# A change to a kernel

A Trainium2 kernel in raw Bass. Each change is traced through the code before it is run; then its result is given, and at the end why.

## The inputs

From the reference program:

~~~python
kernel_name = 'mk_conv_seq_d1_conv_nchw128_1a1f66'
_drawn_inputs = setup_inputs
def setup_inputs(seed: int = 0):
    np.random.seed(seed)
    _w = jnp.asarray
    def _rec_inputs():
        import jax
        import jax.numpy as jnp
        _gk = jax.random.key(seed)
        x = -0.0003957 + 1 * jax.random.normal(jax.random.fold_in(_gk, 1), (32, 128, 56, 56), jnp.float32)
        return x
    x = _rec_inputs()
    def _L0_conv_setup():
        import jax, jax.numpy as jnp
        import numpy as np
        POOL_K = 8
        THRESH = 0.05
        EPS = 1e-05
        def _round_ste(x):
            return x + jax.lax.stop_gradient(jnp.round(x) - x)
        def _quant_act_uint(x, scale, bits):
            n = 2.0 ** bits - 1.0
            return jnp.clip(_round_ste(x / scale), 0.0, n) * scale
        def _quant_weight_per_oc(w, bits):
            n = 2.0 ** (bits - 1) - 1.0
            s = jnp.max(jnp.abs(w), axis=(1, 2, 3), keepdims=True) / n
            return jnp.clip(_round_ste(w / s), -n, n) * s
        def _conv(x, w):
            return jax.lax.conv_general_dilated(x, w, window_strides=(1, 1), padding=((1, 1), (1, 1)), dimension_numbers=('NCHW', 'OIHW', 'NCHW'))
        def _predictor_mask(x):
            B, C, H, W = x.shape
            pooled = x.reshape(B, C, H // POOL_K, POOL_K, W // POOL_K, POOL_K).mean(axis=(3, 5))
            m = pooled >= THRESH
            m = jnp.repeat(jnp.repeat(m, POOL_K, axis=2), POOL_K, axis=3)
            return jax.lax.stop_gradient(m)
        key = jax.random.key(seed)
        k1, k2, k3 = jax.random.split(key, 3)
        x = jax.random.normal(k1, (32, 128, 56, 56), jnp.float32)
        w_high = jax.random.normal(k2, (128, 128, 3, 3), jnp.float32) * 0.05
        w_low = jax.random.normal(k3, (128, 128, 3, 3), jnp.float32) * 0.05
        return {'x': x, 'w_high': w_high, 'w_low': w_low, 'act_scale_high': jnp.float32(0.02), 'act_scale_low': jnp.float32(0.04)}
    _L0_conv_all = _L0_conv_setup()
    _L0_conv_in = {k: v for k, v in _L0_conv_all.items() if k in ('w_high', 'w_low', 'act_scale_high', 'act_scale_low', )}
    del _L0_conv_all
    return {
        "x": x,
        "L0_conv_w_high": _L0_conv_in["w_high"],
        "L0_conv_w_low": _L0_conv_in["w_low"],
        "L0_conv_act_scale_high": _L0_conv_in["act_scale_high"],
        "L0_conv_act_scale_low": _L0_conv_in["act_scale_low"],
    }
def setup_inputs(seed=0):
    import zlib
    import numpy as np
    out = dict(_drawn_inputs(seed))
    spreads = {}
    factors = {}
    for name, (base, spread) in spreads.items():
        noise = np.random.default_rng([zlib.crc32(name.encode()), seed]).standard_normal(out[name].shape)
        drawn = base * np.exp(spread * noise) if base else spread * noise
        out[name] = jnp.asarray(drawn.astype(out[name].dtype))
    for name, factor in factors.items():
        out[name] = (out[name] * factor).astype(out[name].dtype)
    return out
~~~

## The kernel

This version passes the check below.

~~~python
from contextlib import ExitStack
import concourse.bass as bass
from concourse import mybir
ALU = mybir.AluOpType
ACT = mybir.ActivationFunctionType
AX = mybir.AxisListType
F32 = mybir.dt.float32
BF16 = mybir.dt.bfloat16
I16 = mybir.dt.int16
POOL = 8
THRESH = 0.05
EPS = 1e-5
TAPS = 9
BITS = {"h": (8, 8), "l": (4, 4)}
def conv_program(nc, x, w_high, w_low, scale_high, scale_low, y):
    B, C, H, W = x.shape
    OC = w_high.shape[0]
    P = 128
    assert C == P and OC == P and H % POOL == 0 and W % POOL == 0 and B % 2 == 0
    BY, BX = H // POOL, W // POOL
    HW = H * W
    ROWS = POOL
    NB = H // ROWS
    N = ROWS * W
    assert N <= 512
    PITCH = W + 2
    PLANE = (H + 2) * PITCH + 4
    PAIRS = 4
    HALF = 4
    xd = x.rearrange("b c h w -> b c (h w)")
    yd = y.rearrange("b c h w -> b c (h w)")
    with ExitStack() as ctx:
        def sb(name, shape, dt):
            return ctx.enter_context(nc.sbuf_tensor(name, shape, dt))
        def sem(name):
            return ctx.enter_context(nc.semaphore(name))
        psum = ctx.enter_context(nc.psum_tensor("psum", [P, 2 * PAIRS, 512], F32))
        xbuf = [sb(f"xbuf{p}", [P, HW], F32) for p in range(2)]
        ybuf = [sb(f"ybuf{p}", [P, HW], F32) for p in range(2)]
        rounded = {k: sb(f"rounded_{k}", [P, HW], I16) for k in "hl"}
        clipped = {k: sb(f"clipped_{k}", [P, HW], BF16) for k in "hl"}
        plane = {k: [sb(f"plane_{k}{p}", [P, PLANE], BF16) for p in range(2)] for k in "hl"}
        pooled = sb("pooled", [P, BY, BX], F32)
        mask = {k: sb(f"mask_{k}", [P, BY, W], BF16) for k in "hl"}
        wraw = {k: sb(f"wraw_{k}", [P, C, TAPS], F32) for k in "hl"}
        wint = {k: sb(f"wint_{k}", [P, C, TAPS], I16) for k in "hl"}
        wq = {k: sb(f"wq_{k}", [P, TAPS, C], BF16) for k in "hl"}
        wT = {k: sb(f"wT_{k}", [P, TAPS, OC], BF16) for k in "hl"}
        ident = sb("ident", [P, P], BF16)
        act_scale = {k: sb(f"act_scale_{k}", [P, 1], F32) for k in "hl"}
        inv_act = {k: sb(f"inv_act_{k}", [P, 1], F32) for k in "hl"}
        eps_int = {k: sb(f"eps_int_{k}", [P, 1], I16) for k in "hl"}
        q_eps = {k: sb(f"q_eps_{k}", [P, 1], F32) for k in "hl"}
        neg_q_eps = {k: sb(f"neg_q_eps_{k}", [P, 1], F32) for k in "hl"}
        w_scale = {k: sb(f"w_scale_{k}", [P, 1], F32) for k in "hl"}
        w_inv = {k: sb(f"w_inv_{k}", [P, 1], F32) for k in "hl"}
        w_sum = {k: sb(f"w_sum_{k}", [P, 1], F32) for k in "hl"}
        out_scale = {k: sb(f"out_scale_{k}", [P, 1], F32) for k in "hl"}
        bias_part = {k: sb(f"bias_part_{k}", [P, 1], F32) for k in "hl"}
        bias = sb("bias", [P, 1], F32)
        s_scales = sem("scales_loaded")
        s_w = {k: sem(f"w_loaded_{k}") for k in "hl"}
        s_ident = sem("ident_ready")
        s_chain = sem("setup_chain")
        s_setup = sem("setup_done")
        s_wq = {k: sem(f"wq_ready_{k}") for k in "hl"}
        s_wt = {k: sem(f"w_transposed_{k}") for k in "hl"}
        s_wT = {k: sem(f"wT_ready_{k}") for k in "hl"}
        s_x = [sem(f"x_loaded{p}") for p in range(2)]
        s_pooled = sem("x_pooled")
        s_mask = sem("masks_ready")
        s_round = {k: sem(f"rounded_ready_{k}") for k in "hl"}
        s_clip = {k: sem(f"clipped_ready_{k}") for k in "hl"}
        s_plane = {k: sem(f"plane_ready_{k}") for k in "hl"}
        s_high = sem("high_product")
        s_low = sem("low_product")
        s_part = sem("high_scaled")
        s_y = sem("y_ready")
        s_stored = [sem(f"y_stored{p}") for p in range(2)]
        block = ctx.enter_context(nc.Block())
        def inside(k, p):
            return plane[k][p][:, PITCH + 2:PITCH + 2 + H * PITCH].rearrange("p (h w) -> p h w", w=PITCH)[:, :, 0:W]
        def tap(k, p, b, t):
            at = (b * ROWS + t // 3) * PITCH + 1 + t % 3
            return plane[k][p][:, at:at + ROWS * PITCH].rearrange("p (h w) -> p h w", w=PITCH)[:, :, 0:W]
        def first_image(n):
            return isinstance(n, int) and n == 0
        def early(n):
            return isinstance(n, int) and n < 2
        def loaded(i):
            return 16 * i + 16
        def over_images(eng, body):
            body(0, 0, True)
            body(0, 1, True)
            with eng.Fori(1, B // 2 - 1) as i:
                body(i, 0, True)
                body(i, 1, True)
            body(B // 2 - 1, 0, True)
            body(B // 2 - 1, 1, False)
        @block.sync
        def _(sp):
            for k, w in (("h", w_high), ("l", w_low)):
                sp.dma_start(wraw[k][:, :, :].rearrange("p c t -> p (c t)"),
                             w.rearrange("o c a b -> o (c a b)")).then_inc(s_w[k], 16)
            for p in range(2):
                sp.dma_start(xbuf[p][:, :], xd[p, :, :]).then_inc(s_x[p], 16)
            def step(i, p, load):
                n = 2 * i + p
                sp.wait_ge(s_y, n * NB + HALF)
                sp.dma_start(yd[bass.ds(n, 1), :, 0:HALF * N].rearrange("b c n -> (b c) n"),
                             ybuf[p][:, 0:HALF * N]).then_inc(s_stored[p], 16)
                if load:
                    sp.wait_ge(s_pooled, n + 1)
                    sp.wait_ge(s_round["l"], n + 1)
                    sp.dma_start(xbuf[p][:, :], xd[bass.ds(n + 2, 1), :, :].rearrange("b c n -> (b c) n")
                                 ).then_inc(s_x[p], 16)
                sp.wait_ge(s_y, (n + 1) * NB)
                sp.dma_start(yd[bass.ds(n, 1), :, HALF * N:HW].rearrange("b c n -> (b c) n"),
                             ybuf[p][:, HALF * N:HW]).then_inc(s_stored[p], 16)
            with sp.Fori(0, B // 2 - 1) as i:
                step(i, 0, True)
                step(i, 1, True)
            step(B // 2 - 1, 0, False)
            step(B // 2 - 1, 1, False)
            for p in range(2):
                sp.wait_ge(s_stored[p], 32 * (B // 2))
        @block.gpsimd
        def _(pool):
            nc.gpsimd.memset(ident[:, :], 0.0).then_inc(s_ident, 1)
            pool.wait_ge(s_ident, 1)
            nc.gpsimd.affine_select(out=ident[:, :], in_=ident[:, :], compare_op=ALU.not_equal, fill=1.0,
                                    base=0, pattern=[[-1, P]], channel_multiplier=1).then_inc(s_ident, 1)
        @block.tensor
        def _(pe):
            pe.wait_ge(s_ident, 2)
            for n, k in enumerate("hl"):
                pe.wait_ge(s_wq[k], 1)
                for t in range(TAPS):
                    bank = psum[:, 2 * n + t // 8, :].bitcast(BF16)
                    last = nc.tensor.transpose(bank[:, (t % 8) * OC:(t % 8 + 1) * OC], wq[k][:, t, :], ident[:, :])
                last.then_inc(s_wt[k], 1)
            for k in "hl":
                pe.wait_ge(s_wT[k], 2)
            def body(i, p, _):
                n = 2 * i + p
                for b in range(NB):
                    pair = b % PAIRS
                    back = PAIRS if b >= PAIRS else NB - max(c for c in range(NB) if c % PAIRS == pair) + b
                    if b >= PAIRS or not first_image(n):
                        pe.wait_ge(s_y, n * NB + b - back + 1)
                    for k, done in (("h", s_high), ("l", s_low)):
                        if b == 0:
                            pe.wait_ge(s_plane[k], n + 1)
                        for t in range(TAPS):
                            last = nc.tensor.matmul(
                                psum[:, 2 * pair + (k == "l"), 0:N],
                                wT[k][:, t, :], tap(k, p, b, t), start=(t == 0), stop=(t == TAPS - 1))
                        last.then_inc(done, 1)
            over_images(pe, body)
        @block.scalar
        def _(act):
            for k, s in (("h", scale_high), ("l", scale_low)):
                act.dma_start(act_scale[k][:, :], s.to_broadcast([P, 1])).then_inc(s_scales, 16)
            for n, k in enumerate("hl"):
                act.wait_ge(s_wt[k], 1)
                for t0, t1 in ((0, 8), (8, TAPS)):
                    bank = psum[:, 2 * n + t0 // 8, :].bitcast(BF16)
                    nc.scalar.copy(wT[k][:, t0:t1, :], bank[:, 0:(t1 - t0) * OC].rearrange("p (t o) -> p t o", o=OC)
                                   ).then_inc(s_wT[k], 1)
            def quantise(k, i, p):
                act.wait_ge(s_x[p], loaded(i))
                n = 2 * i + p
                if not first_image(n):
                    act.wait_ge(s_clip[k], n)
                nc.scalar.activation(rounded[k][:, :], xbuf[p][:, :], ACT.Relu,
                                     scale=inv_act[k][:, 0:1]).then_inc(s_round[k], 1)
            act.wait_ge(s_setup, 1)
            quantise("h", 0, 0)
            quantise("l", 0, 0)
            def body(i, p, more):
                n = 2 * i + p
                for b in range(NB):
                    if more and b == 1:
                        quantise("h", i + p, 1 - p)
                    if more and b == 3:
                        quantise("l", i + p, 1 - p)
                    if b == 0 and not early(n):
                        act.wait_ge(s_stored[p], 32 * i)
                    act.wait_ge(s_high, n * NB + b + 1)
                    nc.scalar.activation(ybuf[p][:, b * N:(b + 1) * N], psum[:, 2 * (b % PAIRS), 0:N], ACT.Identity,
                                         bias=bias[:, 0:1], scale=out_scale["h"][:, 0:1]).then_inc(s_part, 1)
            over_images(act, body)
        @block.vector
        def _(dve):
            chain = [0]
            def link(ins):
                chain[0] += 1
                ins.then_inc(s_chain, 1)
                dve.wait_ge(s_chain, chain[0])
            dve.wait_ge(s_scales, 32)
            for k in "hl":
                top = 2.0 ** BITS[k][0] - 1.0
                link(nc.vector.reciprocal(inv_act[k][:, :], act_scale[k][:, :]))
                link(nc.vector.tensor_scalar(eps_int[k][:, :], inv_act[k][:, :], EPS, 0.0, ALU.mult, ALU.max))
                link(nc.vector.tensor_scalar(q_eps[k][:, :], eps_int[k][:, :], top, None, ALU.min))
                link(nc.vector.tensor_scalar(neg_q_eps[k][:, :], q_eps[k][:, :], -1.0, None, ALU.mult))
                for p in range(2):
                    link(nc.vector.memset(plane[k][p][:, :], 0.0))
                    link(nc.vector.tensor_scalar(plane[k][p][:, :], plane[k][p][:, :], neg_q_eps[k][:, 0:1], None,
                                                 ALU.add))
            for k in "hl":
                top = 2.0 ** (BITS[k][1] - 1) - 1.0
                dve.wait_ge(s_w[k], 16)
                link(nc.vector.tensor_reduce(w_inv[k][:, :], wraw[k][:, :, :].rearrange("p c t -> p (c t)"), AX.X,
                                             ALU.max, apply_absolute_value=True))
                link(nc.vector.tensor_scalar(w_scale[k][:, :], w_inv[k][:, :], 1.0 / top, None, ALU.mult))
                link(nc.vector.reciprocal(w_inv[k][:, :], w_scale[k][:, :]))
                link(nc.vector.tensor_scalar(wint[k][:, :, :], wraw[k][:, :, :], w_inv[k][:, 0:1], None, ALU.mult))
                nc.vector.tensor_scalar(wq[k][:, :, :].rearrange("p t c -> p c t"), wint[k][:, :, :], top, -top,
                                        ALU.min, ALU.max).then_inc(s_wq[k], 1)
                dve.wait_ge(s_wq[k], 1)
                link(nc.vector.tensor_reduce(w_sum[k][:, :], wq[k][:, :, :].rearrange("p t c -> p (t c)"), AX.X,
                                             ALU.add))
                link(nc.vector.tensor_tensor(out_scale[k][:, :], w_scale[k][:, :], act_scale[k][:, :], ALU.mult))
                link(nc.vector.tensor_tensor(bias_part[k][:, :], w_sum[k][:, :], q_eps[k][:, :], ALU.mult))
                link(nc.vector.tensor_tensor(bias_part[k][:, :], bias_part[k][:, :], out_scale[k][:, :], ALU.mult))
            nc.vector.tensor_tensor(bias[:, :], bias_part["h"][:, :], bias_part["l"][:, :], ALU.add
                                    ).then_inc(s_setup, 1)
            def pool_image(i, p):
                dve.wait_ge(s_x[p], loaded(i))
                nc.vector.tensor_reduce(pooled[:, :, :],
                                        xbuf[p][:, :].rearrange("p (a y b x) -> p a b y x", y=POOL, b=BX, x=POOL),
                                        AX.XY, ALU.add).then_inc(s_pooled, 1)
            def masks(n):
                dve.wait_ge(s_pooled, n + 1)
                for k, op in (("h", ALU.is_ge), ("l", ALU.is_lt)):
                    nc.vector.tensor_scalar(
                        mask[k][:, :, :].rearrange("p a (b x) -> p (a b) x", x=POOL),
                        pooled[:, :, :].rearrange("p a b -> p (a b)").unsqueeze(2).to_broadcast([P, BY * BX, POOL]),
                        1.0 / POOL ** 2, THRESH, ALU.mult, op).then_inc(s_mask, 1)
            def clip(k, n):
                dve.wait_ge(s_round[k], n + 1)
                nc.vector.tensor_scalar(clipped[k][:, :], rounded[k][:, :], 2.0 ** BITS[k][0] - 1.0,
                                        q_eps[k][:, 0:1], ALU.min, ALU.subtract).then_inc(s_clip[k], 1)
            def apply_mask(k, n, p):
                dve.wait_ge(s_clip[k], n + 1)
                dve.wait_ge(s_mask, 2 * (n + 1))
                if not early(n):
                    dve.wait_ge(s_low, (n - 1) * NB)
                nc.vector.tensor_tensor(
                    inside(k, p).rearrange("p (a y) w -> p a y w", y=POOL),
                    clipped[k][:, :].rearrange("p (a y w) -> p a y w", y=POOL, w=W),
                    mask[k][:, :, :].unsqueeze(2).to_broadcast([P, BY, POOL, W]),
                    ALU.mult).then_inc(s_plane[k], 1)
            pool_image(0, 0)
            masks(0)
            for k in "hl":
                clip(k, 0)
                apply_mask(k, 0, 0)
            def body(i, p, more):
                n = 2 * i + p
                for b in range(NB):
                    if more:
                        if b == 0:
                            pool_image(i + p, 1 - p)
                        if b == 1:
                            masks(n + 1)
                        if b == 2:
                            clip("h", n + 1)
                        if b == 3:
                            apply_mask("h", n + 1, 1 - p)
                        if b == 4:
                            clip("l", n + 1)
                        if b == 5:
                            apply_mask("l", n + 1, 1 - p)
                    dve.wait_ge(s_low, n * NB + b + 1)
                    dve.wait_ge(s_part, n * NB + b + 1)
                    part = ybuf[p][:, b * N:(b + 1) * N]
                    nc.vector.scalar_tensor_tensor(part, psum[:, 2 * (b % PAIRS) + 1, 0:N], out_scale["l"][:, 0:1],
                                                   part, ALU.mult, ALU.add).then_inc(s_y, 1)
            over_images(dve, body)
def kernel(x, L0_conv_w_high, L0_conv_w_low, L0_conv_act_scale_high, L0_conv_act_scale_low):
    import numpy as np
    import concourse.bacc as bacc
    from concourse.bass_utils import run_bass_kernel_spmd
    nc = bacc.Bacc("TRN2", target_bir_lowering=False, num_devices=1)
    arrays, args = {}, []
    for name, a in (("x", x), ("w_high", L0_conv_w_high), ("w_low", L0_conv_w_low),
                    ("act_scale_high", L0_conv_act_scale_high), ("act_scale_low", L0_conv_act_scale_low)):
        a = np.ascontiguousarray(a)
        if a.ndim < 2:
            a = a.reshape(1, 1)
        arrays[name] = a
        args.append(nc.dram_tensor(name, a.shape, mybir.dt.from_np(a.dtype), kind="ExternalInput").ap())
    b, _, h, w = arrays["x"].shape
    y = nc.dram_tensor("y", (b, arrays["w_high"].shape[0], h, w), F32, kind="ExternalOutput").ap()
    conv_program(nc, *args, y)
    result = run_bass_kernel_spmd(nc, [arrays], core_ids=[0])
    return result.results[0]["y"]
~~~

## The check

Each version is built for the chip and then run in the instruction-level simulator with its race detector on. The run must end, and the outputs must be finite and agree with the reference within bounds. A version can fail by a data race, a semaphore race, a deadlock, NaN or inf, wrong values, a read of memory that it has not written, or a refusal by the build. The simulator fills memory that was never written with NaN and refuses most reads of bytes that still belong to an earlier tile.

## Change 1, to the kernel above

~~~diff
--- before.py
+++ after.py
@@ -5,7 +5,7 @@
 ACT = mybir.ActivationFunctionType
 AX = mybir.AxisListType
 F32 = mybir.dt.float32
-BF16 = mybir.dt.bfloat16
+F16 = mybir.dt.float16
 I16 = mybir.dt.int16
 POOL = 8
 THRESH = 0.05
@@ -16,17 +16,25 @@
     B, C, H, W = x.shape
     OC = w_high.shape[0]
     P = 128
-    assert C == P and OC == P and H % POOL == 0 and W % POOL == 0 and B % 2 == 0
+    assert C == P and OC == P and H == 56 and W % POOL == 0 and B % 2 == 0 and B >= 6
     BY, BX = H // POOL, W // POOL
     HW = H * W
     ROWS = POOL
-    NB = H // ROWS
     N = ROWS * W
     assert N <= 512
     PITCH = W + 2
     PLANE = (H + 2) * PITCH + 4
     PAIRS = 4
-    HALF = 4
+    BANDS = (("direct", 16), ("winograd", 0), ("direct", 40), ("winograd", 24), ("direct", 48))
+    WINO = [row for kind, row in BANDS if kind == "winograd"]
+    NW = len(WINO)
+    WSTEP = (WINO[1] - WINO[0]) * PITCH
+    UNITS = [(row, j) for kind, row in BANDS for j in ((None,) if kind == "direct" else range(4))]
+    NU = len(UNITS)
+    FIRST_STORE = 24
+    FIRST_APPLY = 4
+    EXTRA = 2 * 3
+    MATS = TAPS + EXTRA
     xd = x.rearrange("b c h w -> b c (h w)")
     yd = y.rearrange("b c h w -> b c (h w)")
     with ExitStack() as ctx:
@@ -37,52 +45,78 @@
         psum = ctx.enter_context(nc.psum_tensor("psum", [P, 2 * PAIRS, 512], F32))
         xbuf = [sb(f"xbuf{p}", [P, HW], F32) for p in range(2)]
         ybuf = [sb(f"ybuf{p}", [P, HW], F32) for p in range(2)]
+        half_sum = sb("half_sum", [P, BY, POOL // 2 * W], F32)
         rounded = {k: sb(f"rounded_{k}", [P, HW], I16) for k in "hl"}
-        clipped = {k: sb(f"clipped_{k}", [P, HW], BF16) for k in "hl"}
-        plane = {k: [sb(f"plane_{k}{p}", [P, PLANE], BF16) for p in range(2)] for k in "hl"}
+        clipped = {k: sb(f"clipped_{k}", [P, HW], F16) for k in "hl"}
+        plane = {k: [sb(f"plane_{k}{p}", [P, PLANE], F16) for p in range(2)] for k in "hl"}
+        v03 = {k: [sb(f"v03_{k}{p}", [P, NW, (2 * ROWS + 1) * PITCH + 4], F16) for p in range(2)] for k in "hl"}
+        v1 = {k: [sb(f"v1_{k}{p}", [P, NW, ROWS * PITCH + 4], F16) for p in range(2)] for k in "hl"}
+        v2 = {k: [sb(f"v2_{k}{p}", [P, NW, ROWS * PITCH + 4], F16) for p in range(2)] for k in "hl"}
         pooled = sb("pooled", [P, BY, BX], F32)
-        mask = {k: sb(f"mask_{k}", [P, BY, W], BF16) for k in "hl"}
+        mask = {k: sb(f"mask_{k}", [P, BY, W], F16) for k in "hl"}
+        parts = [sb(f"parts{w}", [P, 4, N], F32) for w in range(NW)]
+        sums = sb("sums", [P, 2, N], F32)
+        PART_AT = (0, 2, 3, 1)
         wraw = {k: sb(f"wraw_{k}", [P, C, TAPS], F32) for k in "hl"}
         wint = {k: sb(f"wint_{k}", [P, C, TAPS], I16) for k in "hl"}
-        wq = {k: sb(f"wq_{k}", [P, TAPS, C], BF16) for k in "hl"}
-        wT = {k: sb(f"wT_{k}", [P, TAPS, OC], BF16) for k in "hl"}
-        ident = sb("ident", [P, P], BF16)
+        wq = {k: sb(f"wq_{k}", [P, MATS, C], F16) for k in "hl"}
+        g02 = {k: sb(f"g02_{k}", [P, 3, C], F16) for k in "hl"}
+        half_g1 = {k: sb(f"half_g1_{k}", [P, 3, C], F16) for k in "hl"}
+        wT = {k: sb(f"wT_{k}", [P, MATS, OC], F16) for k in "hl"}
+        ident = sb("ident", [P, P], F16)
+        zero = sb("zero", [P, 1], F16)
         act_scale = {k: sb(f"act_scale_{k}", [P, 1], F32) for k in "hl"}
         inv_act = {k: sb(f"inv_act_{k}", [P, 1], F32) for k in "hl"}
         eps_int = {k: sb(f"eps_int_{k}", [P, 1], I16) for k in "hl"}
         q_eps = {k: sb(f"q_eps_{k}", [P, 1], F32) for k in "hl"}
         neg_q_eps = {k: sb(f"neg_q_eps_{k}", [P, 1], F32) for k in "hl"}
+        w_max = {k: sb(f"w_max_{k}", [P, 1], F32) for k in "hl"}
         w_scale = {k: sb(f"w_scale_{k}", [P, 1], F32) for k in "hl"}
         w_inv = {k: sb(f"w_inv_{k}", [P, 1], F32) for k in "hl"}
         w_sum = {k: sb(f"w_sum_{k}", [P, 1], F32) for k in "hl"}
         out_scale = {k: sb(f"out_scale_{k}", [P, 1], F32) for k in "hl"}
+        neg_out_scale = {k: sb(f"neg_out_scale_{k}", [P, 1], F32) for k in "hl"}
         bias_part = {k: sb(f"bias_part_{k}", [P, 1], F32) for k in "hl"}
         bias = sb("bias", [P, 1], F32)
         s_scales = sem("scales_loaded")
         s_w = {k: sem(f"w_loaded_{k}") for k in "hl"}
         s_ident = sem("ident_ready")
         s_chain = sem("setup_chain")
-        s_setup = sem("setup_done")
+        s_act = sem("act_scales_ready")
+        s_border = sem("borders_ready")
+        s_out_scales = sem("out_scales_ready")
         s_wq = {k: sem(f"wq_ready_{k}") for k in "hl"}
         s_wt = {k: sem(f"w_transposed_{k}") for k in "hl"}
         s_wT = {k: sem(f"wT_ready_{k}") for k in "hl"}
         s_x = [sem(f"x_loaded{p}") for p in range(2)]
+        s_half = sem("half_sums_ready")
         s_pooled = sem("x_pooled")
         s_mask = sem("masks_ready")
         s_round = {k: sem(f"rounded_ready_{k}") for k in "hl"}
         s_clip = {k: sem(f"clipped_ready_{k}") for k in "hl"}
         s_plane = {k: sem(f"plane_ready_{k}") for k in "hl"}
+        s_v = {k: sem(f"v_ready_{k}") for k in "hl"}
         s_high = sem("high_product")
         s_low = sem("low_product")
         s_part = sem("high_scaled")
-        s_y = sem("y_ready")
+        s_both = sem("both_scaled")
+        s_sums = sem("sums_ready")
+        s_merged = sem("band_merged")
         s_stored = [sem(f"y_stored{p}") for p in range(2)]
         block = ctx.enter_context(nc.Block())
-        def inside(k, p):
-            return plane[k][p][:, PITCH + 2:PITCH + 2 + H * PITCH].rearrange("p (h w) -> p h w", w=PITCH)[:, :, 0:W]
-        def tap(k, p, b, t):
-            at = (b * ROWS + t // 3) * PITCH + 1 + t % 3
-            return plane[k][p][:, at:at + ROWS * PITCH].rearrange("p (h w) -> p h w", w=PITCH)[:, :, 0:W]
+        def rows(buf, at, count, step=1):
+            return buf[:, at:at + count * step * PITCH].rearrange("p (h s w) -> p h s w", s=step, w=PITCH)[:, :, 0, 0:W]
+        def moving(k, p, row, j, t):
+            if j is None:
+                return rows(plane[k][p], (row + t // 3) * PITCH + 1 + t % 3, ROWS)
+            w = WINO.index(row)
+            if j in (1, 2):
+                return rows((v1, v2)[j - 1][k][p][:, w, :], 1 + t, ROWS)
+            return rows(v03[k][p][:, w, :], (j // 3) * PITCH + 1 + t, ROWS, 2)
+        def stationary(k, j, t):
+            if j is None:
+                return wT[k][:, t, :]
+            return wT[k][:, {0: 0, 1: TAPS, 2: TAPS + 3, 3: 6}[j] + t, :]
         def first_image(n):
             return isinstance(n, int) and n == 0
         def early(n):
@@ -90,83 +124,130 @@
         def loaded(i):
             return 16 * i + 16
         def over_images(eng, body):
-            body(0, 0, True)
-            body(0, 1, True)
+            body(0, 0, 2)
+            body(0, 1, 2)
             with eng.Fori(1, B // 2 - 1) as i:
-                body(i, 0, True)
-                body(i, 1, True)
-            body(B // 2 - 1, 0, True)
-            body(B // 2 - 1, 1, False)
+                body(i, 0, 2)
+                body(i, 1, 2)
+            body(B // 2 - 1, 0, 1)
+            body(B // 2 - 1, 1, 0)
         @block.sync
         def _(sp):
-            for k, w in (("h", w_high), ("l", w_low)):
-                sp.dma_start(wraw[k][:, :, :].rearrange("p c t -> p (c t)"),
-                             w.rearrange("o c a b -> o (c a b)")).then_inc(s_w[k], 16)
-            for p in range(2):
-                sp.dma_start(xbuf[p][:, :], xd[p, :, :]).then_inc(s_x[p], 16)
-            def step(i, p, load):
-                n = 2 * i + p
-                sp.wait_ge(s_y, n * NB + HALF)
-                sp.dma_start(yd[bass.ds(n, 1), :, 0:HALF * N].rearrange("b c n -> (b c) n"),
-                             ybuf[p][:, 0:HALF * N]).then_inc(s_stored[p], 16)
-                if load:
-                    sp.wait_ge(s_pooled, n + 1)
+            sp.dma_start(wraw["h"][:, :, :].rearrange("p c t -> p (c t)"),
+                         w_high.rearrange("o c a b -> o (c a b)")).then_inc(s_w["h"], 16)
+            sp.dma_start(xbuf[0][:, :], xd[0, :, :]).then_inc(s_x[0], 16)
+            sp.dma_start(wraw["l"][:, :, :].rearrange("p c t -> p (c t)"),
+                         w_low.rearrange("o c a b -> o (c a b)")).then_inc(s_w["l"], 16)
+            sp.dma_start(xbuf[1][:, :], xd[1, :, :]).then_inc(s_x[1], 16)
+            def step(i, p, after):
+                n = 2 * i + p
+                cut = FIRST_STORE * W
+                sp.wait_ge(s_both, n * NU + 1)
+                sp.wait_ge(s_merged, n * NW + 1)
+                sp.dma_start(yd[bass.ds(n, 1), :, 0:cut].rearrange("b c n -> (b c) n"),
+                             ybuf[p][:, 0:cut]).then_inc(s_stored[p], 16)
+                if after == 2:
+                    sp.wait_ge(s_half, n + 1)
                     sp.wait_ge(s_round["l"], n + 1)
                     sp.dma_start(xbuf[p][:, :], xd[bass.ds(n + 2, 1), :, :].rearrange("b c n -> (b c) n")
                                  ).then_inc(s_x[p], 16)
-                sp.wait_ge(s_y, (n + 1) * NB)
-                sp.dma_start(yd[bass.ds(n, 1), :, HALF * N:HW].rearrange("b c n -> (b c) n"),
-                             ybuf[p][:, HALF * N:HW]).then_inc(s_stored[p], 16)
+                sp.wait_ge(s_merged, n * NW + NW)
+                sp.wait_ge(s_both, n * NU + NU)
+                sp.dma_start(yd[bass.ds(n, 1), :, cut:HW].rearrange("b c n -> (b c) n"),
+                             ybuf[p][:, cut:HW]).then_inc(s_stored[p], 16)
             with sp.Fori(0, B // 2 - 1) as i:
-                step(i, 0, True)
-                step(i, 1, True)
-            step(B // 2 - 1, 0, False)
-            step(B // 2 - 1, 1, False)
+                step(i, 0, 2)
+                step(i, 1, 2)
+            step(B // 2 - 1, 0, 1)
+            step(B // 2 - 1, 1, 0)
             for p in range(2):
                 sp.wait_ge(s_stored[p], 32 * (B // 2))
         @block.gpsimd
         def _(pool):
+            nc.gpsimd.memset(zero[:, :], 0.0).then_inc(s_ident, 1)
             nc.gpsimd.memset(ident[:, :], 0.0).then_inc(s_ident, 1)
-            pool.wait_ge(s_ident, 1)
+            pool.wait_ge(s_ident, 2)
             nc.gpsimd.affine_select(out=ident[:, :], in_=ident[:, :], compare_op=ALU.not_equal, fill=1.0,
                                     base=0, pattern=[[-1, P]], channel_multiplier=1).then_inc(s_ident, 1)
+            pool.wait_ge(s_act, 1)
+            for k in "hl":
+                for p in range(2):
+                    top = plane[k][p][:, 0:PITCH + 2]
+                    sides = plane[k][p][:, 2 * PITCH:(H + 1) * PITCH].rearrange("p (h w) -> p h w", w=PITCH)[:, :, 0:2]
+                    bottom = plane[k][p][:, (H + 1) * PITCH:PLANE]
+                    for part in (top, sides, bottom):
+                        shape = list(part.shape)
+                        src = zero[:, :].to_broadcast(shape) if len(shape) == 2 else \
+                            zero[:, :].unsqueeze(2).to_broadcast(shape)
+                        nc.gpsimd.tensor_scalar(part, src, neg_q_eps[k][:, 0:1], None, ALU.add
+                                                ).then_inc(s_border, 1)
+            def half_sums(i, p):
+                n = 2 * i + p
+                pool.wait_ge(s_x[p], loaded(i))
+                if not first_image(n):
+                    pool.wait_ge(s_pooled, n)
+                halves = xbuf[p][:, :].rearrange("p (a y w) -> p a y w", a=BY, y=2)
+                nc.gpsimd.tensor_tensor(half_sum[:, :, :], halves[:, :, 0, :], halves[:, :, 1, :], ALU.add
+                                        ).then_inc(s_half, 1)
+            def merge(n, p, w):
+                last_unit = UNITS.index((WINO[w], 3))
+                part = parts[w]
+                pool.wait_ge(s_both, n * NU + last_unit + 1)
+                for e, op in enumerate((ALU.add, ALU.subtract)):
+                    nc.gpsimd.tensor_tensor(sums[:, e, :], part[:, PART_AT[1], :], part[:, PART_AT[2], :], op
+                                            ).then_inc(s_sums, 1)
+                pool.wait_ge(s_sums, 2 * (n * NW + w + 1))
+                out = ybuf[p][:, WINO[w] * W:(WINO[w] + 2 * ROWS) * W]
+                nc.gpsimd.tensor_tensor(out.rearrange("p (h e w) -> p e h w", e=2, w=W),
+                                        part[:, 0:2, :].rearrange("p e (h w) -> p e h w", w=W),
+                                        sums[:, :, :].rearrange("p e (h w) -> p e h w", w=W), ALU.add
+                                        ).then_inc(s_merged, 1)
+            half_sums(0, 0)
+            half_sums(0, 1)
+            def body(i, p, after):
+                n = 2 * i + p
+                if not early(n):
+                    pool.wait_ge(s_stored[p], 32 * i)
+                merge(n, p, 0)
+                if after == 2:
+                    half_sums(i + 1, p)
+                merge(n, p, 1)
+            over_images(pool, body)
         @block.tensor
         def _(pe):
-            pe.wait_ge(s_ident, 2)
+            pe.wait_ge(s_ident, 3)
             for n, k in enumerate("hl"):
-                pe.wait_ge(s_wq[k], 1)
-                for t in range(TAPS):
-                    bank = psum[:, 2 * n + t // 8, :].bitcast(BF16)
+                pe.wait_ge(s_wq[k], 4)
+                for t in range(MATS):
+                    bank = psum[:, 2 * n + t // 8, :].bitcast(F16)
                     last = nc.tensor.transpose(bank[:, (t % 8) * OC:(t % 8 + 1) * OC], wq[k][:, t, :], ident[:, :])
-                last.then_inc(s_wt[k], 1)
+                    if t == 7 or t == MATS - 1:
+                        last.then_inc(s_wt[k], 1)
             for k in "hl":
                 pe.wait_ge(s_wT[k], 2)
+            pe.wait_ge(s_border, 12)
             def body(i, p, _):
                 n = 2 * i + p
-                for b in range(NB):
-                    pair = b % PAIRS
-                    back = PAIRS if b >= PAIRS else NB - max(c for c in range(NB) if c % PAIRS == pair) + b
-                    if b >= PAIRS or not first_image(n):
-                        pe.wait_ge(s_y, n * NB + b - back + 1)
+                for u, (row, j) in enumerate(UNITS):
+                    pair = u % PAIRS
+                    back = PAIRS if u >= PAIRS else NU - max(c for c in range(NU) if c % PAIRS == pair) + u
+                    if u >= PAIRS or not first_image(n):
+                        pe.wait_ge(s_both, n * NU + u - back + 1)
                     for k, done in (("h", s_high), ("l", s_low)):
-                        if b == 0:
-                            pe.wait_ge(s_plane[k], n + 1)
-                        for t in range(TAPS):
-                            last = nc.tensor.matmul(
-                                psum[:, 2 * pair + (k == "l"), 0:N],
-                                wT[k][:, t, :], tap(k, p, b, t), start=(t == 0), stop=(t == TAPS - 1))
+                        if u == 0:
+                            pe.wait_ge(s_plane[k], 2 * n + 2)
+                        if j == 0 and row == WINO[0]:
+                            pe.wait_ge(s_v[k], 3 * n + 3)
+                        count = TAPS if j is None else 3
+                        for t in range(count):
+                            last = nc.tensor.matmul(psum[:, 2 * pair + (k == "l"), 0:N], stationary(k, j, t),
+                                                    moving(k, p, row, j, t), start=(t == 0), stop=(t == count - 1))
                         last.then_inc(done, 1)
             over_images(pe, body)
         @block.scalar
         def _(act):
             for k, s in (("h", scale_high), ("l", scale_low)):
                 act.dma_start(act_scale[k][:, :], s.to_broadcast([P, 1])).then_inc(s_scales, 16)
-            for n, k in enumerate("hl"):
-                act.wait_ge(s_wt[k], 1)
-                for t0, t1 in ((0, 8), (8, TAPS)):
-                    bank = psum[:, 2 * n + t0 // 8, :].bitcast(BF16)
-                    nc.scalar.copy(wT[k][:, t0:t1, :], bank[:, 0:(t1 - t0) * OC].rearrange("p (t o) -> p t o", o=OC)
-                                   ).then_inc(s_wT[k], 1)
             def quantise(k, i, p):
                 act.wait_ge(s_x[p], loaded(i))
                 n = 2 * i + p
@@ -174,21 +255,33 @@
                     act.wait_ge(s_clip[k], n)
                 nc.scalar.activation(rounded[k][:, :], xbuf[p][:, :], ACT.Relu,
                                      scale=inv_act[k][:, 0:1]).then_inc(s_round[k], 1)
-            act.wait_ge(s_setup, 1)
+            act.wait_ge(s_act, 1)
             quantise("h", 0, 0)
             quantise("l", 0, 0)
-            def body(i, p, more):
-                n = 2 * i + p
-                for b in range(NB):
-                    if more and b == 1:
+            for n, k in enumerate("hl"):
+                for m, (t0, t1) in enumerate(((0, 8), (8, MATS))):
+                    act.wait_ge(s_wt[k], m + 1)
+                    bank = psum[:, 2 * n + m, :].bitcast(F16)
+                    nc.scalar.copy(wT[k][:, t0:t1, :], bank[:, 0:(t1 - t0) * OC].rearrange("p (t o) -> p t o", o=OC)
+                                   ).then_inc(s_wT[k], 1)
+            act.wait_ge(s_out_scales, 1)
+            def body(i, p, after):
+                n = 2 * i + p
+                for u, (row, j) in enumerate(UNITS):
+                    if after and u == 0:
                         quantise("h", i + p, 1 - p)
-                    if more and b == 3:
+                    if after and u == 5:
                         quantise("l", i + p, 1 - p)
-                    if b == 0 and not early(n):
+                    if u == 0 and not early(n):
                         act.wait_ge(s_stored[p], 32 * i)
-                    act.wait_ge(s_high, n * NB + b + 1)
-                    nc.scalar.activation(ybuf[p][:, b * N:(b + 1) * N], psum[:, 2 * (b % PAIRS), 0:N], ACT.Identity,
-                                         bias=bias[:, 0:1], scale=out_scale["h"][:, 0:1]).then_inc(s_part, 1)
+                    if j == 0 and not first_image(n):
+                        act.wait_ge(s_merged, (n - 1) * NW + WINO.index(row) + 1)
+                    dst = ybuf[p][:, row * W:row * W + N] if j is None else parts[WINO.index(row)][:, PART_AT[j], :]
+                    act.wait_ge(s_high, n * NU + u + 1)
+                    nc.scalar.activation(dst, psum[:, 2 * (u % PAIRS), 0:N], ACT.Identity,
+                                         bias=0.0 if j in (1, 2) else bias[:, 0:1],
+                                         scale=(neg_out_scale if j == 3 else out_scale)["h"][:, 0:1]
+                                         ).then_inc(s_part, 1)
             over_images(act, body)
         @block.vector
         def _(dve):
@@ -203,33 +296,41 @@
                 link(nc.vector.reciprocal(inv_act[k][:, :], act_scale[k][:, :]))
                 link(nc.vector.tensor_scalar(eps_int[k][:, :], inv_act[k][:, :], EPS, 0.0, ALU.mult, ALU.max))
                 link(nc.vector.tensor_scalar(q_eps[k][:, :], eps_int[k][:, :], top, None, ALU.min))
-                link(nc.vector.tensor_scalar(neg_q_eps[k][:, :], q_eps[k][:, :], -1.0, None, ALU.mult))
-                for p in range(2):
-                    link(nc.vector.memset(plane[k][p][:, :], 0.0))
-                    link(nc.vector.tensor_scalar(plane[k][p][:, :], plane[k][p][:, :], neg_q_eps[k][:, 0:1], None,
-                                                 ALU.add))
-            for k in "hl":
+                last = nc.vector.tensor_scalar(neg_q_eps[k][:, :], q_eps[k][:, :], -1.0, None, ALU.mult)
+                if k == "h":
+                    link(last)
+                else:
+                    last.then_inc(s_act, 1)
+            def quantise_weights(k):
                 top = 2.0 ** (BITS[k][1] - 1) - 1.0
                 dve.wait_ge(s_w[k], 16)
-                link(nc.vector.tensor_reduce(w_inv[k][:, :], wraw[k][:, :, :].rearrange("p c t -> p (c t)"), AX.X,
+                link(nc.vector.tensor_reduce(w_max[k][:, :], wraw[k][:, :, :].rearrange("p c t -> p (c t)"), AX.X,
                                              ALU.max, apply_absolute_value=True))
-                link(nc.vector.tensor_scalar(w_scale[k][:, :], w_inv[k][:, :], 1.0 / top, None, ALU.mult))
+                link(nc.vector.tensor_scalar(w_scale[k][:, :], w_max[k][:, :], 1.0 / top, None, ALU.mult))
                 link(nc.vector.reciprocal(w_inv[k][:, :], w_scale[k][:, :]))
                 link(nc.vector.tensor_scalar(wint[k][:, :, :], wraw[k][:, :, :], w_inv[k][:, 0:1], None, ALU.mult))
-                nc.vector.tensor_scalar(wq[k][:, :, :].rearrange("p t c -> p c t"), wint[k][:, :, :], top, -top,
+                nc.vector.tensor_scalar(wq[k][:, 0:TAPS, :].rearrange("p t c -> p c t"), wint[k][:, :, :], top, -top,
                                         ALU.min, ALU.max).then_inc(s_wq[k], 1)
                 dve.wait_ge(s_wq[k], 1)
-                link(nc.vector.tensor_reduce(w_sum[k][:, :], wq[k][:, :, :].rearrange("p t c -> p (t c)"), AX.X,
+                nc.vector.tensor_tensor(g02[k][:, :, :], wq[k][:, 0:3, :], wq[k][:, 6:9, :], ALU.add
+                                        ).then_inc(s_chain, 1)
+                chain[0] += 1
+                link(nc.vector.tensor_scalar(half_g1[k][:, :, :], wq[k][:, 3:6, :], 0.5, None, ALU.mult))
+                for m, op in enumerate((ALU.add, ALU.subtract)):
+                    at = TAPS + 3 * m
+                    nc.vector.scalar_tensor_tensor(wq[k][:, at:at + 3, :], g02[k][:, :, :], 0.5, half_g1[k][:, :, :],
+                                                   ALU.mult, op).then_inc(s_wq[k], 1)
+                link(nc.vector.tensor_reduce(w_sum[k][:, :], wq[k][:, 0:TAPS, :].rearrange("p t c -> p (t c)"), AX.X,
                                              ALU.add))
                 link(nc.vector.tensor_tensor(out_scale[k][:, :], w_scale[k][:, :], act_scale[k][:, :], ALU.mult))
+                link(nc.vector.tensor_scalar(neg_out_scale[k][:, :], out_scale[k][:, :], -1.0, None, ALU.mult))
                 link(nc.vector.tensor_tensor(bias_part[k][:, :], w_sum[k][:, :], q_eps[k][:, :], ALU.mult))
-                link(nc.vector.tensor_tensor(bias_part[k][:, :], bias_part[k][:, :], out_scale[k][:, :], ALU.mult))
-            nc.vector.tensor_tensor(bias[:, :], bias_part["h"][:, :], bias_part["l"][:, :], ALU.add
-                                    ).then_inc(s_setup, 1)
-            def pool_image(i, p):
-                dve.wait_ge(s_x[p], loaded(i))
+                nc.vector.tensor_tensor(bias_part[k][:, :], bias_part[k][:, :], out_scale[k][:, :], ALU.mult
+                                        ).then_inc(s_wq[k], 1)
+            def pool_image(n):
+                dve.wait_ge(s_half, n + 1)
                 nc.vector.tensor_reduce(pooled[:, :, :],
-                                        xbuf[p][:, :].rearrange("p (a y b x) -> p a b y x", y=POOL, b=BX, x=POOL),
+                                        half_sum[:, :, :].rearrange("p a (y b x) -> p a b y x", b=BX, x=POOL),
                                         AX.XY, ALU.add).then_inc(s_pooled, 1)
             def masks(n):
                 dve.wait_ge(s_pooled, n + 1)
@@ -242,42 +343,89 @@
                 dve.wait_ge(s_round[k], n + 1)
                 nc.vector.tensor_scalar(clipped[k][:, :], rounded[k][:, :], 2.0 ** BITS[k][0] - 1.0,
                                         q_eps[k][:, 0:1], ALU.min, ALU.subtract).then_inc(s_clip[k], 1)
-            def apply_mask(k, n, p):
-                dve.wait_ge(s_clip[k], n + 1)
-                dve.wait_ge(s_mask, 2 * (n + 1))
-                if not early(n):
-                    dve.wait_ge(s_low, (n - 1) * NB)
+            def apply_mask(k, n, p, part):
+                a0, a1 = ((0, FIRST_APPLY), (FIRST_APPLY, BY))[part]
+                if part == 0:
+                    dve.wait_ge(s_clip[k], n + 1)
+                    dve.wait_ge(s_mask, 2 * n + 2)
+                    if not early(n):
+                        dve.wait_ge(s_low, (n - 1) * NU)
+                inside = rows(plane[k][p], PITCH + 2 + a0 * POOL * PITCH, (a1 - a0) * POOL)
                 nc.vector.tensor_tensor(
-                    inside(k, p).rearrange("p (a y) w -> p a y w", y=POOL),
-                    clipped[k][:, :].rearrange("p (a y w) -> p a y w", y=POOL, w=W),
-                    mask[k][:, :, :].unsqueeze(2).to_broadcast([P, BY, POOL, W]),
+                    inside.rearrange("p (a y) w -> p a y w", y=POOL),
+                    clipped[k][:, a0 * POOL * W:a1 * POOL * W].rearrange("p (a y w) -> p a y w", y=POOL, w=W),
+                    mask[k][:, a0:a1, :].unsqueeze(2).to_broadcast([P, a1 - a0, POOL, W]),
                     ALU.mult).then_inc(s_plane[k], 1)
-            pool_image(0, 0)
+            def transform(k, n, p, which):
+                if which == 0:
+                    dve.wait_ge(s_plane[k], 2 * n + 2)
+                def source(r, count, step):
+                    flat = plane[k][p][:, :]
+                    at = (WINO[0] + r) * PITCH
+                    if step == 1:
+                        return bass.AP(flat.tensor, flat.offset + at, [list(flat.ap[0]), [WSTEP, NW], [1, count * PITCH]])
+                    return bass.AP(flat.tensor, flat.offset + at,
+                                   [list(flat.ap[0]), [WSTEP, NW], [step * PITCH, count], [1, PITCH]])
+                if which == 0:
+                    nc.vector.tensor_tensor(v03[k][p][:, :, 0:2 * ROWS * PITCH], source(0, 2 * ROWS, 1),
+                                            source(2, 2 * ROWS, 1), ALU.subtract).then_inc(s_v[k], 1)
+                else:
+                    dst, op = ((v1, ALU.add), (v2, ALU.subtract))[which - 1]
+                    nc.vector.tensor_tensor(
+                        dst[k][p][:, :, 0:ROWS * PITCH].rearrange("p b (h w) -> p b h w", w=PITCH),
+                        source(2, ROWS, 2), source(1, ROWS, 2), op).then_inc(s_v[k], 1)
+            quantise_weights("h")
+            pool_image(0)
             masks(0)
             for k in "hl":
                 clip(k, 0)
-                apply_mask(k, 0, 0)
-            def body(i, p, more):
-                n = 2 * i + p
-                for b in range(NB):
-                    if more:
-                        if b == 0:
-                            pool_image(i + p, 1 - p)
-                        if b == 1:
-                            masks(n + 1)
-                        if b == 2:
-                            clip("h", n + 1)
-                        if b == 3:
-                            apply_mask("h", n + 1, 1 - p)
-                        if b == 4:
-                            clip("l", n + 1)
-                        if b == 5:
-                            apply_mask("l", n + 1, 1 - p)
-                    dve.wait_ge(s_low, n * NB + b + 1)
-                    dve.wait_ge(s_part, n * NB + b + 1)
-                    part = ybuf[p][:, b * N:(b + 1) * N]
-                    nc.vector.scalar_tensor_tensor(part, psum[:, 2 * (b % PAIRS) + 1, 0:N], out_scale["l"][:, 0:1],
-                                                   part, ALU.mult, ALU.add).then_inc(s_y, 1)
+            for k in "hl":
+                for part in range(2):
+                    apply_mask(k, 0, 0, part)
+                if k == "h":
+                    quantise_weights("l")
+                    dve.wait_ge(s_wq["l"], 4)
+                    nc.vector.tensor_tensor(bias[:, :], bias_part["h"][:, :], bias_part["l"][:, :], ALU.add
+                                            ).then_inc(s_out_scales, 1)
+            for k in "hl":
+                if k == "h":
+                    dve.wait_ge(s_border, 12)
+                for which in range(3):
+                    transform(k, 0, 0, which)
+            def ahead(u, m, q):
+                if u == 0:
+                    pool_image(m)
+                    masks(m)
+                if u == 1:
+                    clip("h", m)
+                if u == 3:
+                    apply_mask("h", m, q, 0)
+                if u == 5:
+                    apply_mask("h", m, q, 1)
+                    transform("h", m, q, 0)
+                if u == 6:
+                    transform("h", m, q, 1)
+                if u == 7:
+                    transform("h", m, q, 2)
+                if u == 8:
+                    clip("l", m)
+                if u == 9:
+                    apply_mask("l", m, q, 0)
+                if u == 10:
+                    apply_mask("l", m, q, 1)
+                    for which in range(3):
+                        transform("l", m, q, which)
+            def body(i, p, after):
+                n = 2 * i + p
+                for u, (row, j) in enumerate(UNITS):
+                    if after:
+                        ahead(u, n + 1, 1 - p)
+                    dve.wait_ge(s_low, n * NU + u + 1)
+                    dve.wait_ge(s_part, n * NU + u + 1)
+                    part = ybuf[p][:, row * W:row * W + N] if j is None else parts[WINO.index(row)][:, PART_AT[j], :]
+                    nc.vector.scalar_tensor_tensor(part, psum[:, 2 * (u % PAIRS) + 1, 0:N],
+                                                   (neg_out_scale if j == 3 else out_scale)["l"][:, 0:1],
+                                                   part, ALU.mult, ALU.add).then_inc(s_both, 1)
             over_images(dve, body)
 def kernel(x, L0_conv_w_high, L0_conv_w_low, L0_conv_act_scale_high, L0_conv_act_scale_low):
     import numpy as np
~~~

### Trace

1. Hunks, in order.
- BF16 becomes F16. The asserts now demand H == 56 and B >= 6.
- NB and HALF go. BANDS, WINO, UNITS, NU, MATS and FIRST_STORE come in.
- New buffers: half_sum, v03, v1, v2, parts, sums, g02, half_g1, zero, w_max, neg_out_scale. wq and wT grow to 15 matrices.
- New semaphores: s_act, s_border, s_out_scales, s_half, s_v, s_both, s_sums, s_merged. s_setup and s_y go.
- `inside`/`tap` become `rows`/`moving`/`stationary`.
- SP: load order changes, and the store is cut at row 24.
- Pool: writes plane borders, half sums and the merge.
- PE: 15 transposes per k, then 11 units per image.
- ACT: copies come after the first quantise; it writes parts or ybuf.
- DVE: the plane memsets go. Weight combinations, split apply_mask and transform come in.

2. Constants. W = 56, PITCH = 58, N = 448, PLANE = 58*58+4 = 3368. WINO = [0, 24], NW = 2, WSTEP = 1392. UNITS: u0 direct 16, u1-4 winograd 0, u5 direct 40, u6-9 winograd 24, u10 direct 48. NU = 11. The rows 0-15, 16-23, 24-39, 40-47 and 48-55 cover the image once.

3. Space. In bytes per partition: xbuf and ybuf 50176, half_sum 6272, rounded and clipped 25088, plane 26944, v03 15840, v1 and v2 14976, pooled and mask 1764, parts 14336, sums 3584, wraw 9216, wint 4608, wq 7680, g02 and half_g1 3072, wT 7680, plus under 1 KiB of small tensors. That is about 192000, well under the roughly 208 KiB the Trainium skill's SBUF page calls usable.

4. Plane borders, since the memsets are gone. `top` writes 0..59, `sides` writes columns 0 and 1 of rows 2..56, and `bottom` writes 57*58..3367. `inside` starts at PITCH+2 and fills columns 2..57 of rows 1..56. Together they cover every element. The largest direct read is row 48, t = 8: at = 50*58+3 = 2903, last element 2903+7*58+55 = 3364, inside `bottom`. There are 2*2*3 = 12 border increments; PE and DVE both wait for `s_border, 12` before reading borders. The source `zero` is covered by `pool.wait_ge(s_ident, 2)`, and neg_q_eps by `pool.wait_ge(s_act, 1)`. The plane is fully written.

5. Setup counts. s_wq[k] gets 1 from the quantised weights, 2 from the two combinations and 1 from bias_part: 4, which PE awaits. s_ident reaches 3, which PE awaits. s_wt gives 1 after t = 7 and 2 after t = 14; ACT reads the first bank while PE writes the next one, so no bank is shared. bias_part["h"] is read without a DVE wait on s_wq["h"] reaching 4. Many later DVE instructions have been waited on by then, such as `dve.wait_ge(s_clip[k], n + 1)`, so the risk is small.

6. Could the setup stall? ACT needs only s_act for the first quantise. DVE's clip needs s_round; wq["l"] follows on DVE; PE then transposes it; ACT copies it. Pool's half_sums(0,1) needs s_pooled >= 1, which pool_image(0) gives. No cycle appears.

7. Steady-state image n. half_sums for n+2 waits s_pooled >= n+2, given by DVE's u == 0 of body n, whose own s_half >= n+2 came from the Pool's previous body. SP's reload waits s_half and s_round["l"] at n+1. ACT's reuse of parts waits s_merged at (n-1)*2+w+1. Pool's merge waits s_both at n*11+5 and n*11+10. PE's bank reuse for n = 0, u = 4 waits s_both >= 1; for u = 0 of later images, back = 11-8+0 = 3, giving n*11-2, which is unit 8 of the previous image, the last on pair 0. These hold.

8. Transform algebra. v03 row r = d[r]-d[r+2]: even rows give d0-d2, odd rows d1-d3. v1 = d2+d1 and v2 = d2-d1. Weights are g0, (g0+g2)/2 ± g1/2, g2. Outputs m0+m1+m2 and m1-m2-m3, with m3 scaled by neg_out_scale. PART_AT puts j = 0 and j = 3 in slots 0 and 1, and j = 1, 2 in slots 2 and 3; the merge matches.

9. Who writes the v buffers over the range PE reads? v1 has 8*58+4 = 468 elements per band. Its writer is `dst[k][p][:, :, 0:ROWS * PITCH]`, elements 0..463. The reader is `rows((v1, v2)[j - 1][k][p][:, w, :], 1 + t, ROWS)`. For t = 2, at = 3; the slice 3..466 fits, and row 7, column 55 is 3+7*58+55 = 464. Is element 464 written anywhere? It is the right pad of the last row, kept as column 0 of a ninth row that the transform never produces.

10. The same for v03: the writer covers `0:2 * ROWS * PITCH`, elements 0..927. For j = 0, t = 2 the last read is 3+14*58+55 = 870, which is written. For j = 3, at = 58+3 = 61 and the last read is 61+14*58+55 = 928, one past the writer's end.

11. Is there another writer, a memset or a border fill? The Pool border loop touches only `plane[k][p]`, its memsets only zero and ident, and DVE has no memset left. The allocation leaves 4 spare elements in v1 and v2 and 62 in v03, and no line fills them. Bands are separate rows of the tensor, so band 1 does not cover band 0's tail.

12. First encounter. Image 0, u = 2 (row 0, j = 1), k = "h", t = 2: the moving operand holds element 464 of v1_h0, never written and filled with NaN by the simulator. The column lands in output row 7, column 55 of the band's PSUM tile; after the scaling, merge would carry it into y. It occurs on every schedule, for both bands and both k.

13. Remaining places. The sums buffer is rewritten by the next merge after being read on the same Pool engine, each core on its own partitions; this is at most a possible concern. The race detector's view of interleaved border and inside writes involves disjoint bytes. Neither is as certain as step 12.

14. Weighing. The certain fault is PE's read of the unwritten tails of v1, v2 and v03, at the third unit of the first image. It would show as NaN fill being read; the cause is a read of memory never written, ranked above NaN as such. The forecast is failure by that read.

Verdict before the run: it reads memory that it has not written, or goes out of bounds (chance of passing: 4 in 100).

### Result

The version read memory that it had not written, or went out of bounds.

~~~text
RuntimeError: Attempt to read data for sbuf tensor v1_h0 (id: 23) accessed memory that's partially uninitialized
~~~

## Trying a fix

Steps 9 to 12 found this fault. The message names `v1_h0`: the `t = 2` read of step 12 takes element 464, while the writer of step 9 stops at 463. The same slip stands for `v2`, and for element 928 of `v03` (step 10). The tails need the transformed border: twice `neg_q_eps` in `v1`, zero in the others.

~~~diff
--- before.py
+++ after.py
@@ -182,4 +182,10 @@
                         nc.gpsimd.tensor_scalar(part, src, neg_q_eps[k][:, 0:1], None, ALU.add
                                                 ).then_inc(s_border, 1)
+                    nc.gpsimd.memset(v03[k][p][:, :, 2 * ROWS * PITCH:(2 * ROWS + 1) * PITCH + 4], 0.0
+                                     ).then_inc(s_border, 1)
+                    nc.gpsimd.memset(v2[k][p][:, :, ROWS * PITCH:ROWS * PITCH + 4], 0.0).then_inc(s_border, 1)
+                    nc.gpsimd.tensor_scalar(v1[k][p][:, :, ROWS * PITCH:ROWS * PITCH + 4],
+                                            zero[:, :].unsqueeze(2).to_broadcast([P, NW, 4]),
+                                            neg_q_eps[k][:, 0:1], 2.0, ALU.add, ALU.mult).then_inc(s_border, 1)
             def half_sums(i, p):
                 n = 2 * i + p
@@ -226,5 +232,5 @@
             for k in "hl":
                 pe.wait_ge(s_wT[k], 2)
-            pe.wait_ge(s_border, 12)
+            pe.wait_ge(s_border, 24)
             def body(i, p, _):
                 n = 2 * i + p
@@ -390,5 +396,5 @@
             for k in "hl":
                 if k == "h":
-                    dve.wait_ge(s_border, 12)
+                    dve.wait_ge(s_border, 24)
                 for which in range(3):
                     transform(k, 0, 0, which)
~~~

Pool fills every tail once, in both bands, both parities and both `k`. The transforms stop at 463 and 927, so the constants survive all images. Four passes of the loop now give six increments each, 24, and PE and DVE both await 24. No space is added. The new risks are the mixed scalar operands on Pool and a fault hidden behind the first, such as the reuse of `sums`; the other counts hold on recounting. Chance of passing: 84 in 100.

The patched version failed with a data race.

~~~text
RaceCondition: Single-core race (core 0)
WRITE(sums) without proper synchronization with prior op READ(sums) which is Pool instruction #41, but this WRITE is only synchronized with Pool instructions through #40.
Prior Instruction I-201 :  PL TensorTensor wait:S[sums_ready]>=4 out=[dt.float32@ybuf0_set+1344:[[3136, 128], [56, 2], [112, 8], [1, 56]]] in=[dt.float32@parts1_set:[[1792, 128], [1, 896]], dt.float32@sums_set:[[896, 128], [1, 896]]] op=AluOpType.add  update:S[band_merged]++1
Current Instruction I-203 :  PL TensorTensor wait:S[both_scaled]>=16 out=[dt.float32@sums_set:[[896, 128], [1, 448]]] in=[dt.float32@parts0_set+896:[[1792, 128], [1, 448]], dt.float32@parts0_set+1344:[[1792, 128], [1, 448]]] op=AluOpType.add  update:S[sums_ready]++1
~~~

### A second try, on top of the first

The first fault is gone and another that it hid now shows: the run read the filled tails and reached the second image. The message names Pool's READ of `sums` in the final add of image 0, band 1 (`parts1`, out at 1344 = 24*56), and the next WRITE of `sums`, image 1, band 0, behind `both_scaled` >= 16 = 11+4+1. That count comes from DVE's work on the products and does not depend on image 0's last merge, so the detector sees Pool only through #40, while the read is #41. `merge`, new with the change, lacks a wait for its own previous reader. With one `sums` buffer for both bands, a repair has to make the write follow all earlier merges. `s_merged` already counts these: before merge n, w it must reach n * NW + w. A wait ahead of the loop covers both writes of `sums`.

~~~diff
--- before.py
+++ after.py
@@ -200,4 +200,6 @@
                 part = parts[w]
                 pool.wait_ge(s_both, n * NU + last_unit + 1)
+                if w or not first_image(n):
+                    pool.wait_ge(s_merged, n * NW + w)
                 for e, op in enumerate((ALU.add, ALU.subtract)):
                     nc.gpsimd.tensor_tensor(sums[:, e, :], part[:, PART_AT[1], :], part[:, PART_AT[2], :], op
~~~

Each merge raises `s_merged` once, so n * NW + w stands for every earlier reader of `sums`; the wait is on finished work of Pool itself and cannot deadlock. Other rewritten buffers hold on recounting: `pooled` by `s_mask`, `mask` and `clipped` by `s_plane`, `half_sum` by `s_pooled`, `parts` by `s_merged`. What remains is a fault later in the loop or at its end, since the run stopped in image 1. Chance of passing: 88 in 100.

The patched version passed the check.

The run confirms both repairs together; the patched version was not run on a chip. The fills cure the unwritten reads, and the wait cures the missing order instead of quieting the check. It gives up any overlap between a merge's first writes and the previous merge. For band 1 with `after == 2` it adds nothing: `half_sums` waits for an x load that SP issues after `s_merged` reaches n * NW + 1. The passing run shows no other place to mend.

## Why change 1 failed

The first rule comes from the first message: every element that a matmul's moving operand reads must have been written. Before the change, `memset(plane[k][p][:, :], 0.0)` and the add after it covered the whole buffer that `tap` read. The repair is a cure: a zero in the tail of `v1` would also have silenced the message, but it is the right value only where `q_eps` is 0, as it is with the drawn scales 0.02 and 0.04.

The second rule comes from the race message: an engine instruction that rewrites a buffer needs a wait that implies the earlier reader's completion or, where both run on one engine, an explicit drain between them, also on Pool. Before the change Pool rewrote only `ident`, behind its own wait.

A chip could be harmed by the unwritten tails, depending on what those bytes hold: the stray element enters a product that reaches column 55 of rows 14, 15, 38 and 39.

The trace in hindsight. Steps 9 to 12 decided the first fault. One slip is found: step 6 says that ACT needs only `s_act` for the first quantise, but `quantise` also begins with `act.wait_ge(s_x[p], loaded(i))`; SP's first load of x meets that wait, so no cycle follows. The recount gives 12 border increments before the repair, 24 in the patched version, and a space sum a little over 191000 bytes. Step 12's path of NaN into y was conditional; the run stopped at the read. Step 13 looked at the right buffer, `sums`, but weighed it as "at most a possible concern"; once the tails were filled, the check reported it. Its remark that each core keeps to its own partitions describes the engine and gives the check no wait. Step 5's doubt about bias_part["h"] did not come true: the patched version passed without a wait added there.

To carry over. When padded rows are replaced by transformed copies read at shifted offsets, compute the last element read for the largest shift and compare it with the writer's end; where the tail stands for padding, fill it with that padding's transform, not merely with any value. For each scratch buffer that a loop rewrites, find the wait or explicit drain that implies its last reader's completion, even when reader and writer share an engine.
